# A change to a kernel

A Trainium2 kernel in raw Bass. Each change is traced through the code before it is run; then its result is given, and at the end why.

## The inputs

From the reference program:

~~~python
kernel_name = 'mk_flamingo_gated_d1_seqx_r2_82c4ff'
~~~

The reference program's inputs, by name, type and shape:

~~~text
x: float32 [2, 2048, 512]
ctx_1024: float32 [2, 128, 512]
mask_BxSxS2_bk0: bool [2, 2048, 128]
g_xattn: float32 [1]
g_ffn: float32 [1]
L0_xattn_Wq: float32 [512, 512]
L0_xattn_Wkv: float32 [512, 1024]
L0_xattn_Wproj: float32 [512, 512]
L0_xattn_bproj: float32 [512]
L0_ffn_W: float32 [32, 512, 512]
L0_ffn_b: float32 [32, 512]
L0_ffn_ids: int32 [8]
L0_ffn_weights: float32 [8]
~~~

## The kernel

This version passes the check below. Parts that the changes do not touch are left out, as marked.

~~~python
from contextlib import ExitStack
import numpy as np
import concourse.bass as bass
from concourse import mybir
def flamingo_program(nc, x, ctx_in, mask, g_attn, g_ffn, wq, wkv, wproj, bproj, ffn_w, ffn_b, ids,
                     weights, const, neg, out):
    F32, F32R, BF16, U8 = mybir.dt.float32, mybir.dt.float32r, mybir.dt.bfloat16, mybir.dt.uint8
    ALU, ACT, AX = mybir.AluOpType, mybir.ActivationFunctionType, mybir.AxisListType
    P = 128
    B, N, C = x.shape
    M = ctx_in.shape[1]
    H = 16
    D = C // H
    SCALE = float(D) ** -0.5
    EPS = 1e-5
    KB = C // P
    HG = P // D
    T = 4
    TOK = T * P
    CHUNKS = B * N // TOK
    KROWS = 3 * D + 2
    NK = ids.shape[0]
    HROW = H * 2
    assert M == P and HG == 4 and KB == 4 and B == 2
    REP = 16 * 3 * HG
    ROWS = 32
# ... lines 27 to 31 left out
    with ctx:
        def sb(name, shape, dt, where=ctx):
            return where.enter_context(nc.sbuf_tensor(name, shape, dt))
        def sem(name):
            return ctx.enter_context(nc.semaphore(name))
        with ExitStack() as early:
            wkv_raw = sb("wkv_raw", [P, KB, 2 * C], F32, early)
            wq_raw = sb("wq_raw", [P, KB, C], F32, early)
            wp_raw = sb("wp_raw", [P, KB, C], F32, early)
        q_stack = sb("q_stack", [P, H, TOK], F32R)
        with ExitStack() as early:
            ctx_sb = sb("ctx_sb", [P, B, C], F32, early)
            ctx_t = sb("ctx_t", [P, KB, B * M], F32, early)
        with ExitStack() as early:
            q_hi = sb("q_hi", [P, KB, TOK], F32R, early)
            q_lo = sb("q_lo", [P, KB, TOK], F32R, early)
        probs = sb("probs", [P, 2 * HG, TOK], F32)
        with ExitStack() as early:
            w_raw = [sb(f"w_raw{i}", [P, KB, C], F32, early) for i in range(2)]
        lhs_hi = sb("lhs_hi", [P, KB, TOK], F32R)
        lhs_lo = sb("lhs_lo", [P, KB, TOK], F32R)
        with ExitStack() as early:
            w_acc = sb("w_acc", [P, KB, C], F32, early)
        scratch = sb("scratch", [P, T, C], F32)
        recip, newton, o_full = scratch[:, 0:2, :], scratch[:, 2, :], scratch[:, 3, :]
        xn_hi = sb("xn_hi", [P, KB, TOK], F32R)
        xn_lo = sb("xn_lo", [P, KB, TOK], F32R)
        xin = sb("xin", [P, T, C], F32)
        xres = [sb(f"xres{i}", [P, T, C], F32) for i in range(2)]
        wq_hi = sb("wq_hi", [P, KB, C], F32R)
        wq_lo = sb("wq_lo", [P, KB, C], F32R)
        wp_hi = sb("wp_hi", [P, KB, C], F32R)
# ... lines 64 to 71 left out
        bias_p = sb("bias_p", [P, C], F32)
        bias_f = sb("bias_f", [P, C], F32)
        b_raw = [sb(f"b_raw{i}", [P, C], F32) for i in range(2)]
        ident_sb = sb("ident_sb", [P, P], F32)
        ident = ident_sb[:]
        select = sb("select", [P, KB, P], F32R)
        neg_ident = sb("neg_ident", [P, P], BF16)
# ... lines 79 to 82 left out
        ident_bf = sb("ident_bf", [P, P], BF16)
        gates = sb("gates", [P, 2], F32)
        tanh_g = sb("tanh_g", [P, 2], F32)
        neg_tg = sb("neg_tg", [P, 1], F32)
        mix = sb("mix", [P, NK], F32)
# ... lines 88 to 101 left out
        pack = sb("pack", [P, T, 4 * H], F32)
        pack_t = sb("pack_t", [2 * HROW, TOK], F32R)
        bank = [ctx.enter_context(nc.psum_tensor(f"bank{i}", [P, TOK], F32)) for i in range(8)]
        s_const, s_gates, s_ctx = sem("const_in"), sem("gates_in"), sem("ctx_in")
        s_wkv, s_wq, s_wp = sem("wkv_in"), sem("wq_in"), sem("wp_in")
        s_w, s_wmix = [sem("w_in0"), sem("w_in1")], sem("w_mixed")
        x_in, res_in = sem("x_in"), [sem("res_in0"), sem("res_in1")]
        mask_in = sem("mask_in")
        setup_v, setup_a, setup_p = sem("setup_v"), sem("setup_a"), sem("setup_p")
        s_tanh, s_ctxt_mm, s_ctxt = sem("tanh_ready"), sem("ctx_t_mm"), sem("ctx_t_ready")
        s_kv_mm, s_khi, s_klo, s_v = sem("kv_mm"), sem("k_hi_ready"), sem("k_lo_ready"), sem("v_ready")
        s_kst, s_kdiag, s_kones = sem("k_stack_in"), sem("k_diag_ready"), sem("k_ones_ready")
        s_wqs, s_wph, s_wpl = sem("wq_split"), sem("wp_hi_ready"), sem("wp_lo_ready")
# ... lines 115 to 119 left out
        mx_mm, mx_read = sem("mx_mm"), sem("mx_read")
# ... lines 121 to 125 left out
        nt_ready, o_ready = sem("nt_ready"), sem("o_ready")
        oh_ready, ol_ready = sem("oh_ready"), sem("ol_ready")
# ... lines 128 to 136 left out
        def wait_apart(engine, signal, value):
            engine.wait_ge(signal, value)
            engine.sem_inc(passed)
        def in_steps(engine, step):
            with engine.Fori(0, (CHUNKS - 2) // 2) as i:
                step(2 * i, i, 0, 2)
                step(2 * i + 1, i, 1, 2)
            step(CHUNKS - 2, (CHUNKS - 2) // 2, 0, 1)
            step(CHUNKS - 1, (CHUNKS - 2) // 2, 1, 0)
        def chunk_of(view, i, b, after):
            n = (b + after) % 2
            c = i + (b + after) // 2
            if isinstance(c, int):
                return view[n, c]
            return view[n, bass.ds(c, 1)].rearrange("o p t d -> (o p) t d")
        @block.sync
        def _(sp):
            def load_x(c, i, b, after):
                if not (isinstance(c, int) and c == 0):
                    wait_apart(sp, xt_mm, 4 * c)
                sp.dma_start(xin[:], chunk_of(x_v, i, b, after)).then_inc(x_in, 16)
            def load_res(i, b):
                sp.dma_start(xres[b][:], chunk_of(x_v, i, b, 0)).then_inc(res_in[b], 16)
            def load_mask(c, i, b, after):
                if not (isinstance(c, int) and c == 0):
                    wait_apart(sp, mask_ready, c)
                sp.dma_start(mask_u8[:], chunk_of(mask_v, i, b, after)).then_inc(mask_in, 16)
            def copy_q(c):
                sp.wait_ge(qh_ready, 4 * c + 4)
                sp.wait_ge(ql_ready, 4 * c + 4)
                stack = q_stack[:].bitcast(F32).rearrange("p (g h) n -> p g h n", h=HG)
                for block_no, part in enumerate((q_hi, q_lo, q_hi)):
                    for h in range(HG):
                        sp.dma_start(stack[D * block_no:D * block_no + D, :, h, :],
                                     part[D * h:D * h + D, :, :].bitcast(F32)).then_inc(q_copied, 16)
            def copy_max(c):
                sp.wait_ge(pack_ready, c + 1)
                for r in range(2):
                    sp.dma_start(q_stack[3 * D + r:3 * D + r + 1, :, :].bitcast(F32),
                                 pack_t[r * H:r * H + H, :].bitcast(F32)).then_inc(max_copied, 16)
            load_x(0, 0, 0, 0)
            sp.dma_start(ident_sb[:], const[:, 0:P]).then_inc(s_const, 16)
            sp.dma_start(b_raw[0][:], const[:, P:]).then_inc(s_const, 16)
            sp.dma_start(ctx_sb[:], ctx_in.rearrange("b p d -> p b d")).then_inc(s_ctx, 16)
            sp.dma_start(wkv_raw[:], wkv.rearrange("(k p) n -> p k n", p=P)).then_inc(s_wkv, 16)
            sp.dma_start(wq_raw[:], wq.rearrange("(k p) n -> p k n", p=P)).then_inc(s_wq, 16)
            load_mask(0, 0, 0, 0)
            sp.dma_start(neg_ident[:], neg[:, 0:P]).then_inc(s_const, 16)
            sp.dma_start(ident_bf[:], neg[:, P:2 * P]).then_inc(s_const, 16)
            sp.dma_start(gates[:, 0:1], g_attn.partition_broadcast(P)).then_inc(s_gates, 16)
            sp.dma_start(gates[:, 1:2], g_ffn.partition_broadcast(P)).then_inc(s_gates, 16)
            sp.dma_start(mix[:], weights.partition_broadcast(P)).then_inc(s_gates, 16)
            sp.dma_start(bias_p[:], bproj.partition_broadcast(P)).then_inc(s_gates, 16)
            sp.dma_start(wp_raw[:], wproj.rearrange("(k p) n -> p k n", p=P)).then_inc(s_wp, 16)
            def load_adapter(k):
                a = sp.value_load(ids[k:k + 1].unsqueeze(0), min_val=0, max_val=ffn_w.shape[0] - 1)
                if k >= 2:
                    sp.wait_ge(s_wmix, 2 * (k - 1))
                sp.dma_start(w_raw[k % 2][:], ffn_v[bass.ds(a, 1)].rearrange(
                    "o p t d -> (o p) t d")).then_inc(s_w[k % 2], 16)
                sp.dma_start(b_raw[k % 2][:], ffn_b[bass.ds(a, 1), :].rearrange(
                    "o d -> (o d)").partition_broadcast(P)).then_inc(s_w[k % 2], 16)
            load_x(1, 0, 1, 0)
            load_res(0, 0)
            load_res(0, 1)
            sp.wait_ge(s_khi, KB)
            sp.wait_ge(s_klo, KB)
            stack = k_stack[:].bitcast(F32).rearrange("p b (g h) m -> p (b g) h m", h=HG)
            for block_no, part in enumerate((k_hi, k_hi, k_lo)):
                for h in range(HG):
                    sp.dma_start(stack[D * block_no:D * block_no + D, :, h, :],
                                 part[D * h:D * h + D, :, :].bitcast(F32)).then_inc(s_kst, 16)
            sp.wait_ge(setup_v, 1)
            load_adapter(0)
            load_adapter(1)
            copy_q(0)
            copy_max(0)
            for k in range(2, NK):
                load_adapter(k)
            def step(s, i, b, ahead):
                if ahead >= 2:
                    load_x(s + 2, i, b, 2)
                if ahead >= 1:
                    load_mask(s + 1, i, b, 1)
                    copy_q(s + 1)
                    copy_max(s + 1)
                for t in range(T):
                    wait_apart(sp, upper_read, 4 * s + 5 + t)
                    sp.dma_start(chunk_of(out_v, i, b, 0)[:, t, :], xres[b][:, t, :]).then_inc(stored, 16)
                if ahead >= 2:
                    wait_apart(sp, stored, 64 * s + 64)
                    sp.dma_start(xres[b][:], chunk_of(x_v, i, b, 2)).then_inc(res_in[b], 16)
# ... lines 229 to 231 left out
        def _(pool):
            def convert_mask(c):
                if not (isinstance(c, int) and c == 0):
                    pool.wait_ge(maskt_mm, c)
                wait_apart(pool, mask_in, 16 * c + 16)
                nc.gpsimd.tensor_copy(mask_bf[:], mask_u8[:]).then_inc(mask_ready, 1)
            def norm1(c):
                pool.wait_ge(stat1, 6 * c + 6)
                nc.gpsimd.tensor_tensor(rs1[:], ve1[:], m_half[:], ALU.pow).then_inc(rstd1, 1)
                wait_apart(pool, rstd1, c + 1)
                for t in range(T):
                    nc.gpsimd.tensor_scalar(xin[:, t, :], xin[:, t, :], nm1[:, t:t + 1],
                                            rs1[:, t:t + 1], ALU.add, ALU.mult).then_inc(xn_ready, 1)
            nc.gpsimd.memset(m_half[:], -0.5).then_inc(setup_p, 1)
            nc.gpsimd.memset(ones[:], 1.0).then_inc(setup_p, 1)
            nc.gpsimd.memset(k_diag[:].bitcast(F32), 0.0).then_inc(setup_p, 1)
            pool.wait_ge(setup_p, 3)
            norm1(0)
            convert_mask(0)
            norm1(1)
            def step(s, i, b, ahead):
                if ahead >= 1:
                    convert_mask(s + 1)
                pool.wait_ge(res_in[b], 16 * i + 16)
                if b == 0:
                    pool.wait_ge(setup_v, 4)
                nc.gpsimd.tensor_tensor(xres[b][:], xres[b][:], bias_p[:].unsqueeze(1).to_broadcast(
                    [P, T, C]), ALU.add).then_inc(res_ready, 1)
                for g in range(KB):
                    wait_apart(pool, o_ready, 4 * s + g + 1)
                    nc.gpsimd.tensor_copy(lhs_hi[:, g, :], o_full).then_inc(oh_ready, 1)
                if ahead >= 2:
                    norm1(s + 2)
                for t in range(T):
                    pool.wait_ge(stat2, 12 * s + 3 * t + 3)
                    nc.gpsimd.tensor_tensor(rs2[:, t:t + 1], ve2[:, t:t + 1], m_half[:, t:t + 1],
                                            ALU.pow).then_inc(rstd2, 1)
                    wait_apart(pool, rstd2, 4 * s + t + 1)
                    nc.gpsimd.tensor_scalar(scratch[:, t, :], xres[b][:, t, :], nm2[:, t:t + 1],
                                            rs2[:, t:t + 1], ALU.add, ALU.mult).then_inc(h_ready, 1)
                for t in range(T):
                    pool.wait_ge(h_ready, 4 * s + t + 1)
                    nc.gpsimd.tensor_tensor(xres[b][:, t, :], xres[b][:, t, :], bias_f[:],
                                            ALU.add).then_inc(x1b_ready, 1)
            in_steps(pool, step)
        @block.scalar
        def _(act):
            def xt_high(c):
                for t in range(T):
                    act.wait_ge(xt_mm, 4 * c + t + 1)
                    nc.scalar.copy(xn_hi[:, :, t * P:t * P + P],
                                   bank[t][:].rearrange("p (k n) -> p k n", k=KB)).then_inc(xt_hi, 1)
            def q_high(c):
                for g in range(KB):
                    act.wait_ge(q_mm, 4 * c + g + 1)
                    nc.scalar.copy(q_hi[:, g, :], bank[g][:]).then_inc(qh_ready, 1)
            def pad_exponential(c):
                act.wait_ge(m_neg, c + 1)
                nc.scalar.activation(pad_exp[:], max_neg[:], ACT.Exp, scale=SCALE).then_inc(m_pad, 1)
            def move_pack(c):
                act.wait_ge(pack_mm, c + 1)
                nc.scalar.copy(pack_t[:], bank[0][0:2 * HROW, :]).then_inc(pack_ready, 1)
            def move_mask(c):
                act.wait_ge(maskt_mm, c + 1)
                nc.scalar.copy(mask_t[:], bank[1][:].bitcast(BF16)[:, 0:TOK]).then_inc(maskt_ready, 1)
            act.wait_ge(s_gates, 64)
            nc.scalar.activation(tanh_g[:], gates[:], ACT.Tanh).then_inc(s_tanh, 1)
            nc.scalar.preload_act_table_set("natural_log_exp_and_others")
            xt_high(0)
            for b in range(B):
                act.wait_ge(s_ctxt_mm, b + 1)
                nc.scalar.copy(ctx_t[:, :, b * M:b * M + M],
                               bank[4 + b][:].rearrange("p (k n) -> p k n", k=KB)).then_inc(s_ctxt, 1)
            act.wait_ge(s_wq, 16)
            nc.scalar.copy(wq_hi[:], wq_raw[:]).then_inc(s_wqs, 1)
            for g in range(KB):
                act.wait_ge(s_kv_mm, g + 1)
                nc.scalar.copy(k_hi[:].rearrange("p (b g) m -> p g b m", b=B)[:, g],
                               bank[g][:, 0:B * M].rearrange("p (b m) -> p b m", b=B)).then_inc(s_khi, 1)
            for b in range(B):
                act.wait_ge(s_kv_mm, KB + b + 1)
                nc.scalar.copy(v_sb[:, b, :], bank[6 + b][:]).then_inc(s_v, 1)
            act.wait_ge(setup_v, 5)
            nc.scalar.copy(wp_hi[:], wp_raw[:]).then_inc(s_wph, 1)
            q_high(0)
            pad_exponential(0)
            xt_high(1)
            move_pack(0)
            move_mask(0)
            for k in range(KB):
                act.wait_ge(s_wft_mm, k + 1)
                nc.scalar.copy(wf_hi[:, k, :], bank[4 + k][:]).then_inc(s_wf, 1)
            def step(s, i, b, ahead):
                def exponentials(g):
                    for h in range(HG * g, HG * g + HG):
                        act.wait_ge(st_mm, 16 * s + h + 1)
                        if h % HG == 0 and g >= 2:
                            act.wait_ge(u_mm, 4 * s + g - 1)
                        nc.scalar.activation(probs[:, h % (2 * HG), :], bank[h % HG][:], ACT.Exp,
                                             scale=SCALE).then_inc(exp_ready, 1)
                def reciprocal(g):
                    act.wait_ge(z_mm, 4 * s + g + 1)
                    if g >= 2:
                        act.wait_ge(o_ready, 4 * s + g - 1)
                    nc.scalar.activation(recip[:, g % 2, :], bank[5 + 2 * (g % 2)][:],
                                         ACT.Ln).then_inc(ln_ready, 1)
                    act.wait_ge(ln_ready, 4 * s + g + 1)
                    nc.scalar.activation(recip[:, g % 2, :], recip[:, g % 2, :], ACT.Exp,
                                         scale=-1.0).then_inc(rc_ready, 1)
                exponentials(0)
                exponentials(1)
                reciprocal(0)
                exponentials(2)
                reciprocal(1)
                exponentials(3)
                reciprocal(2)
                reciprocal(3)
                if ahead >= 1:
                    q_high(s + 1)
                    pad_exponential(s + 1)
                if ahead >= 2:
                    xt_high(s + 2)
                def high(t):
                    act.wait_ge(ht_mm, 4 * s + t + 1)
                    nc.scalar.copy(lhs_hi[:, :, t * P:t * P + P],
                                   bank[4 + t][:].rearrange("p (k n) -> p k n", k=KB)).then_inc(ht_hi, 1)
                for t in range(T):
                    high(t)
                if ahead >= 1:
                    move_pack(s + 1)
                    move_mask(s + 1)
            in_steps(act, step)
        @block.vector
        def _(dve):
            def stats1(c):
                dve.wait_ge(x_in, 16 * c + 16)
                if not (isinstance(c, int) and c == 0):
                    dve.wait_ge(xn_ready, 4 * c)
                for t in range(T):
                    nc.vector.bn_stats(bn1[:, t, :], xin[:, t, :]).then_inc(stat1, 1)
                wait_apart(dve, stat1, 6 * c + 4)
                for t in range(T):
                    last = nc.vector.bn_aggr(mv1[:, t, :], bn1[:, t, :])
                last.then_inc(stat1, 1)
                dve.wait_ge(stat1, 6 * c + 5)
                nc.vector.tensor_scalar(nm1[:], mv1[:, :, 0], -1.0, None, ALU.mult)
                nc.vector.tensor_scalar(ve1[:], mv1[:, :, 1], EPS, None, ALU.add).then_inc(stat1, 1)
            def xt_low(c):
                for t in range(T):
                    dve.wait_ge(xt_hi, 4 * c + t + 1)
                    part = slice(t * P, t * P + P)
                    nc.vector.tensor_tensor(xn_lo[:, :, part], bank[t][:].rearrange("p (k n) -> p k n", k=KB),
                                            xn_hi[:, :, part].bitcast(F32), ALU.subtract).then_inc(xt_lo, 1)
            def q_low(c):
                for g in range(KB):
                    dve.wait_ge(qh_ready, 4 * c + g + 1)
                    nc.vector.tensor_tensor(q_lo[:, g, :], bank[g][:], q_hi[:, g, :].bitcast(F32),
                                            ALU.subtract).then_inc(ql_ready, 1)
            def read_max(c, t):
                for g in range(KB):
                    dve.wait_ge(mx_mm, 16 * c + 4 * t + g + 1)
                    nc.vector.tensor_reduce(max_raw[:, t, HG * g:HG * g + HG],
                                            bank[g][:].rearrange("p (h m) -> p h m", h=HG),
                                            AX.X, ALU.max).then_inc(mx_read, 1)
            def pack_max(c):
                dve.wait_ge(mx_read, 16 * c + 16)
                nc.vector.tensor_scalar(max_neg[:], max_raw[:], -1.0, 0.0, ALU.mult,
                                        ALU.min).then_inc(m_neg, 1)
                dve.wait_ge(m_neg, c + 1)
                high, low = pack[:, :, 0:H], pack[:, :, H:2 * H]
                nc.vector.tensor_copy(high.bitcast(F32R), max_neg[:]).then_inc(m_pack, 1)
                dve.wait_ge(m_pack, 4 * c + 1)
                nc.vector.tensor_tensor(low.bitcast(F32R), max_neg[:], high, ALU.subtract).then_inc(m_pack, 1)
                dve.wait_ge(m_pad, c + 1)
                high, low = pack[:, :, 2 * H:3 * H], pack[:, :, 3 * H:4 * H]
                nc.vector.tensor_copy(high.bitcast(F32R), pad_exp[:]).then_inc(m_pack, 1)
                dve.wait_ge(m_pack, 4 * c + 3)
                nc.vector.tensor_tensor(low.bitcast(F32R), pad_exp[:], high, ALU.subtract).then_inc(m_pack, 1)
            nc.vector.memset(k_stack[3 * D:4 * D, :, :, :].bitcast(F32), 1.0).then_inc(s_kones, 1)
            stats1(0)
            dve.wait_ge(s_const, 64)
            nc.vector.tensor_copy(select[:].rearrange("p k n -> p (k n)"), b_raw[0][:]).then_inc(setup_v, 1)
            dve.wait_ge(s_tanh, 1)
            nc.vector.tensor_scalar(neg_tg[:], tanh_g[:, 0:1], -1.0, None, ALU.mult).then_inc(setup_v, 1)
            nc.vector.tensor_scalar(mix[:], mix[:], tanh_g[:, 1:2], None, ALU.mult).then_inc(setup_v, 1)
            nc.vector.tensor_scalar(bias_p[:], bias_p[:], tanh_g[:, 0:1], None, ALU.mult).then_inc(setup_v, 1)
            xt_low(0)
            stats1(1)
            dve.wait_ge(s_wqs, 1)
            nc.vector.tensor_tensor(wq_lo[:], wq_raw[:], wq_hi[:].bitcast(F32), ALU.subtract).then_inc(s_wqs, 1)
            dve.wait_ge(setup_p, 3)
            for g in range(KB):
                dve.wait_ge(s_khi, g + 1)
                nc.vector.tensor_tensor(k_lo[:].rearrange("p (b g) m -> p g b m", b=B)[:, g],
                                        bank[g][:, 0:B * M].rearrange("p (b m) -> p b m", b=B),
                                        k_hi[:].bitcast(F32).rearrange("p (b g) m -> p g b m", b=B)[:, g],
                                        ALU.subtract).then_inc(s_klo, 1)
            for h in range(HG):
                rows = slice(D * h, D * h + D)
                last = nc.vector.tensor_copy(k_diag[rows, :, h * M:h * M + M], k_hi[rows, :, :].bitcast(F32))
            last.then_inc(s_kdiag, 1)
            dve.wait_ge(s_wp, 16)
            dve.wait_ge(setup_v, 2)
            nc.vector.tensor_scalar(wp_raw[:], wp_raw[:], neg_tg[:], None, ALU.mult).then_inc(setup_v, 1)
            dve.wait_ge(s_wph, 1)
            nc.vector.tensor_tensor(wp_lo[:], wp_raw[:], wp_hi[:].bitcast(F32), ALU.subtract).then_inc(s_wpl, 1)
            q_low(0)
            for t in range(T):
                read_max(0, t)
            pack_max(0)
            xt_low(1)
            for k in range(NK):
                dve.wait_ge(s_w[k % 2], 32 * (k // 2) + 32)
                if k == 0:
                    dve.wait_ge(setup_v, 3)
                    nc.vector.tensor_scalar(w_acc[:], w_raw[0][:], mix[:, 0:1], None, ALU.mult).then_inc(s_wmix, 1)
                    nc.vector.tensor_scalar(bias_f[:], b_raw[0][:], mix[:, 0:1], None, ALU.mult).then_inc(s_wmix, 1)
                else:
                    dve.wait_ge(s_wmix, 2 * k)
                    flat = lambda a: a[:].rearrange("p k n -> p (k n)")
                    nc.vector.scalar_tensor_tensor(out=flat(w_acc), in0=flat(w_raw[k % 2]), scalar=mix[:, k:k + 1],
                                                   in1=flat(w_acc), op0=ALU.mult, op1=ALU.add).then_inc(s_wmix, 1)
                    nc.vector.scalar_tensor_tensor(out=bias_f[:], in0=b_raw[k % 2][:], scalar=mix[:, k:k + 1],
                                                   in1=bias_f[:], op0=ALU.mult, op1=ALU.add).then_inc(s_wmix, 1)
            for k in range(KB):
                dve.wait_ge(s_wf, k + 1)
                nc.vector.tensor_tensor(wf_lo[:, k, :], bank[4 + k][:], wf_hi[:, k, :].bitcast(F32),
                                        ALU.subtract).then_inc(upper_read, 1)
            def step(s, i, b, ahead):
                def newton_step(g):
                    z, u = bank[5 + 2 * (g % 2)], bank[4 + 2 * (g % 2)]
                    r = recip[:, g % 2, :]
                    dve.wait_ge(rc_ready, 4 * s + g + 1)
                    nc.vector.tensor_tensor(newton, z[:], r, ALU.mult).then_inc(nt_ready, 1)
                    dve.wait_ge(nt_ready, 8 * s + 2 * g + 1)
                    nc.vector.scalar_tensor_tensor(out=r, in0=newton, scalar=2.0, in1=r,
                                                   op0=ALU.subtract, op1=ALU.mult).then_inc(nt_ready, 1)
                    dve.wait_ge(nt_ready, 8 * s + 2 * g + 2)
                    dve.wait_ge(u_mm, 4 * s + g + 1)
                    nc.vector.tensor_tensor(o_full, u[:], r, ALU.mult).then_inc(o_ready, 1)
                    dve.wait_ge(oh_ready, 4 * s + g + 1)
                    nc.vector.tensor_tensor(lhs_lo[:, g, :], o_full, lhs_hi[:, g, :].bitcast(F32),
                                            ALU.subtract).then_inc(ol_ready, 1)
                for g in range(KB):
                    newton_step(g)
                if ahead >= 2:
                    stats1(s + 2)
                if ahead >= 1:
                    q_low(s + 1)
                dve.wait_ge(res_ready, s + 1)
                for t in range(T):
                    dve.wait_ge(pj_mm, 4 * s + t + 1)
                    nc.vector.tensor_tensor(xres[b][:, t, :], bank[4 + t][:], xres[b][:, t, :],
                                            ALU.add).then_inc(x1_ready, 1)
                    dve.wait_ge(x1_ready, 4 * s + t + 1)
                    nc.vector.bn_stats(bn2[:, t, :], xres[b][:, t, :]).then_inc(stat2, 1)
                    wait_apart(dve, stat2, 12 * s + 3 * t + 1)
                    nc.vector.bn_aggr(mv2[:, t, :], bn2[:, t, :]).then_inc(stat2, 1)
                    dve.wait_ge(stat2, 12 * s + 3 * t + 2)
                    nc.vector.tensor_scalar(nm2[:, t:t + 1], mv2[:, t, 0:1], -1.0, None, ALU.mult)
                    nc.vector.tensor_scalar(ve2[:, t:t + 1], mv2[:, t, 1:2], EPS, None,
                                            ALU.add).then_inc(stat2, 1)
                    if ahead >= 1:
                        read_max(s + 1, t)
                if ahead >= 1:
                    pack_max(s + 1)
                if ahead >= 2:
                    xt_low(s + 2)
                for t in range(T):
                    dve.wait_ge(ht_hi, 4 * s + t + 1)
                    part = slice(t * P, t * P + P)
                    nc.vector.tensor_tensor(lhs_lo[:, :, part], bank[4 + t][:].rearrange("p (k n) -> p k n", k=KB),
                                            lhs_hi[:, :, part].bitcast(F32), ALU.subtract).then_inc(ht_lo, 1)
                for t in range(T):
                    dve.wait_ge(ff_mm, 4 * s + t + 1)
                    dve.wait_ge(x1b_ready, 4 * s + t + 1)
                    nc.vector.tensor_tensor(xres[b][:, t, :], bank[4 + t][:], xres[b][:, t, :],
                                            ALU.add).then_inc(upper_read, 1)
            in_steps(dve, step)
        @block.tensor
        def _(pe):
            mm = nc.tensor.matmul
            def split_product(dst, lhs_h, lhs_l, rhs_h, rhs_l):
                for k in range(KB):
                    mm(dst, lhs_h(k), rhs_h(k), start=(k == 0), stop=False)
                    mm(dst, lhs_h(k), rhs_l(k), start=False, stop=False)
                    last = mm(dst, lhs_l(k), rhs_h(k), start=False, stop=(k == KB - 1))
                return last
            def transpose_x(c, first_bank_wait):
                for t in range(T):
                    first_bank_wait(t)
                    pe.wait_ge(xn_ready, 4 * c + t + 1)
                    for k in range(KB):
                        last = nc.tensor.transpose(bank[t][:, k * P:k * P + P], xin[:, t, k * P:k * P + P], ident)
                    last.then_inc(xt_mm, 1)
            def queries(c):
                pe.wait_ge(xt_hi, 4 * c + 4)
                pe.wait_ge(xt_lo, 4 * c + 4)
                for g in range(KB):
                    cols = slice(g * P, g * P + P)
                    split_product(bank[g][:], lambda k: wq_hi[:, k, cols], lambda k: wq_lo[:, k, cols],
                                  lambda k: xn_hi[:, k, :], lambda k: xn_lo[:, k, :]).then_inc(q_mm, 1)
            def scores_for_max(c, b, t):
                for g in range(KB):
                    if t == 0:
                        pe.wait_ge(ql_ready, 4 * c + g + 1)
                    else:
                        pe.wait_ge(mx_read, 16 * c + 4 * (t - 1) + g + 1)
                    mm(bank[g][:].rearrange("p (h m) -> p h m", h=HG), neg_ident[:],
                       mask_bf[:, t:t + 1, :].to_broadcast([P, HG, M]), start=True, stop=False)
                    mm(bank[g][:], q_hi[:, g, t * P:t * P + P], k_diag[:, b * KB + g, :],
                       start=False, stop=True).then_inc(mx_mm, 1)
            def transpose_pack(c):
                wait_apart(pe, m_pack, 4 * c + 4)
                for t in range(T):
                    last = nc.tensor.transpose(bank[0][0:2 * HROW, t * P:t * P + P], pack[:, t, :], ident)
                last.then_inc(pack_mm, 1)
            def transpose_mask(c):
                for t in range(T):
                    last = nc.tensor.transpose(bank[1][:].bitcast(BF16)[:, t * P:t * P + P], mask_bf[:, t, :],
                                               ident_bf[:])
                last.then_inc(maskt_mm, 1)
            pe.wait_ge(s_const, 64)
            transpose_x(0, lambda t: None)
            pe.wait_ge(s_ctx, 16)
            for b in range(B):
                for k in range(KB):
                    last = nc.tensor.transpose(bank[4 + b][:, k * P:k * P + P], ctx_sb[:, b, k * P:k * P + P], ident)
                last.then_inc(s_ctxt_mm, 1)
            pe.wait_ge(s_wkv, 16)
            pe.wait_ge(s_ctxt, B)
            for g in range(KB):
                pe.wait_ge(xt_lo, g + 1)
                for k in range(KB):
                    last = mm(bank[g][:, 0:B * M], wkv_raw[:, k, g * P:g * P + P], ctx_t[:, k, :],
                              start=(k == 0), stop=(k == KB - 1))
                last.then_inc(s_kv_mm, 1)
            for b in range(B):
                for k in range(KB):
                    last = mm(bank[6 + b][:], ctx_t[:, k, b * M:b * M + M], wkv_raw[:, k, C:2 * C],
                              start=(k == 0), stop=(k == KB - 1))
                last.then_inc(s_kv_mm, 1)
            pe.wait_ge(s_wqs, 2)
            pe.wait_ge(s_klo, KB)
            queries(0)
            pe.wait_ge(s_kdiag, 1)
            pe.wait_ge(mask_ready, 1)
            for t in range(T):
                scores_for_max(0, 0, t)
            transpose_x(1, lambda t: pe.wait_ge(mx_read, 16))
            pe.wait_ge(xt_lo, 8)
            transpose_pack(0)
            transpose_mask(0)
            pe.wait_ge(s_wmix, 2 * NK)
            pe.wait_ge(s_v, B)
            for k in range(KB):
                for o in range(KB):
# ... lines 589 to 592 left out
            pe.wait_ge(s_kones, 1)
            pe.wait_ge(setup_v, 1)
            def step(s, i, b, ahead):
                def scores(g):
                    for h in range(HG * g, HG * g + HG):
                        dst = bank[h % HG][:]
                        if g >= 1:
                            pe.wait_ge(exp_ready, 16 * s + h - HG + 1)
                        mm(dst, neg_ident[:], mask_t[:], start=True, stop=False)
                        mm(dst, k_stack[0:KROWS, b, h, :], q_stack[0:KROWS, h, :], start=False,
                           stop=True).then_inc(st_mm, 1)
# ... lines 604 to 637 left out
                pe.wait_ge(ol_ready, 4 * s + 4)
                pe.wait_ge(s_wpl, 1)
                for t in range(T):
                    part = slice(t * P, t * P + P)
                    split_product(bank[4 + t][:], lambda k: lhs_hi[:, k, part], lambda k: lhs_lo[:, k, part],
                                  lambda k: wp_hi[:, k, :], lambda k: wp_lo[:, k, :]).then_inc(pj_mm, 1)
                    if ahead >= 1:
                        scores_for_max(s + 1, 1 - b, t)
                if ahead >= 2:
                    transpose_x(s + 2, lambda t: pe.wait_ge(mx_read, 16 * s + 32) if t == 0 else None)
                def transpose_h(t):
                    pe.wait_ge(h_ready, 4 * s + t + 1)
                    for k in range(KB):
                        last = nc.tensor.transpose(bank[4 + t][:, k * P:k * P + P], scratch[:, t, k * P:k * P + P],
                                                   ident)
                    last.then_inc(ht_mm, 1)
                def ffn(t):
                    part = slice(t * P, t * P + P)
                    pe.wait_ge(ht_lo, 4 * s + t + 1)
                    split_product(bank[4 + t][:], lambda k: lhs_hi[:, k, part], lambda k: lhs_lo[:, k, part],
                                  lambda k: wf_hi[:, k, :], lambda k: wf_lo[:, k, :]).then_inc(ff_mm, 1)
                for t in range(3):
                    transpose_h(t)
                ffn(0)
                transpose_h(3)
                if ahead >= 1:
                    if ahead >= 2:
# ... lines 665 to 670 left out
_INS = ['x', 'ctx_1024', 'mask_BxSxS2_bk0', 'g_xattn', 'g_ffn', 'L0_xattn_Wq', 'L0_xattn_Wkv',
        'L0_xattn_Wproj', 'L0_xattn_bproj', 'L0_ffn_W', 'L0_ffn_b', 'L0_ffn_ids', 'L0_ffn_weights']
def kernel(**inputs):
# ... lines 674 to 678 left out
    def add(name, a):
        arrays[name] = a
        args.append(nc.dram_tensor(name, a.shape, mybir.dt.from_np(a.dtype), kind="ExternalInput").ap())
# ... lines 682 to 685 left out
    const = np.zeros((p, p + groups * p), np.float32)
# ... lines 687 to 692 left out
    neg = np.concatenate([np.eye(p) * -1e38, np.eye(p)], axis=1).astype(ml_dtypes.bfloat16)
    add("const_bf16", neg)
    shape = inputs['x'].shape
    args.append(nc.dram_tensor("out_0", shape, mybir.dt.float32, kind="ExternalOutput").ap())
# ... lines 697 to 700 left out
~~~

## The check

Each version is built for the chip and then run in the instruction-level simulator with its race detector on. The run must end, and the outputs must be finite and agree with the reference within bounds. A version can fail by a data race, a semaphore race, a deadlock, NaN or inf, wrong values, a read of memory that it has not written, or a refusal by the build. The simulator fills memory that was never written with NaN and refuses most reads of bytes that still belong to an earlier tile.

## Change 1, to the kernel above

~~~diff
--- before.py
+++ after.py
@@ -102,7 +102,7 @@
         pack = sb("pack", [P, T, 4 * H], F32)
         pack_t = sb("pack_t", [2 * HROW, TOK], F32R)
         bank = [ctx.enter_context(nc.psum_tensor(f"bank{i}", [P, TOK], F32)) for i in range(8)]
-        s_const, s_gates, s_ctx = sem("const_in"), sem("gates_in"), sem("ctx_in")
+        s_ident, s_const, s_gates, s_ctx = sem("ident_in"), sem("const_in"), sem("gates_in"), sem("ctx_in")
         s_wkv, s_wq, s_wp = sem("wkv_in"), sem("wq_in"), sem("wp_in")
         s_w, s_wmix = [sem("w_in0"), sem("w_in1")], sem("w_mixed")
         x_in, res_in = sem("x_in"), [sem("res_in0"), sem("res_in1")]
@@ -174,20 +174,6 @@
                 for r in range(2):
                     sp.dma_start(q_stack[3 * D + r:3 * D + r + 1, :, :].bitcast(F32),
                                  pack_t[r * H:r * H + H, :].bitcast(F32)).then_inc(max_copied, 16)
-            load_x(0, 0, 0, 0)
-            sp.dma_start(ident_sb[:], const[:, 0:P]).then_inc(s_const, 16)
-            sp.dma_start(b_raw[0][:], const[:, P:]).then_inc(s_const, 16)
-            sp.dma_start(ctx_sb[:], ctx_in.rearrange("b p d -> p b d")).then_inc(s_ctx, 16)
-            sp.dma_start(wkv_raw[:], wkv.rearrange("(k p) n -> p k n", p=P)).then_inc(s_wkv, 16)
-            sp.dma_start(wq_raw[:], wq.rearrange("(k p) n -> p k n", p=P)).then_inc(s_wq, 16)
-            load_mask(0, 0, 0, 0)
-            sp.dma_start(neg_ident[:], neg[:, 0:P]).then_inc(s_const, 16)
-            sp.dma_start(ident_bf[:], neg[:, P:2 * P]).then_inc(s_const, 16)
-            sp.dma_start(gates[:, 0:1], g_attn.partition_broadcast(P)).then_inc(s_gates, 16)
-            sp.dma_start(gates[:, 1:2], g_ffn.partition_broadcast(P)).then_inc(s_gates, 16)
-            sp.dma_start(mix[:], weights.partition_broadcast(P)).then_inc(s_gates, 16)
-            sp.dma_start(bias_p[:], bproj.partition_broadcast(P)).then_inc(s_gates, 16)
-            sp.dma_start(wp_raw[:], wproj.rearrange("(k p) n -> p k n", p=P)).then_inc(s_wp, 16)
             def load_adapter(k):
                 a = sp.value_load(ids[k:k + 1].unsqueeze(0), min_val=0, max_val=ffn_w.shape[0] - 1)
                 if k >= 2:
@@ -196,9 +182,25 @@
                     "o p t d -> (o p) t d")).then_inc(s_w[k % 2], 16)
                 sp.dma_start(b_raw[k % 2][:], ffn_b[bass.ds(a, 1), :].rearrange(
                     "o d -> (o d)").partition_broadcast(P)).then_inc(s_w[k % 2], 16)
+            sp.dma_start(ident_sb[:], const[:, 0:P]).then_inc(s_ident, 16)
+            sp.dma_start(ctx_sb[:], ctx_in.rearrange("b p d -> p b d")).then_inc(s_ctx, 16)
+            load_x(0, 0, 0, 0)
+            sp.dma_start(wkv_raw[:], wkv.rearrange("(k p) n -> p k n", p=P)).then_inc(s_wkv, 16)
+            sp.dma_start(wq_raw[:], wq.rearrange("(k p) n -> p k n", p=P)).then_inc(s_wq, 16)
+            sp.dma_start(gates[:, 0:1], g_attn.partition_broadcast(P)).then_inc(s_gates, 16)
+            sp.dma_start(gates[:, 1:2], g_ffn.partition_broadcast(P)).then_inc(s_gates, 16)
+            sp.dma_start(mix[:], weights.partition_broadcast(P)).then_inc(s_gates, 16)
+            sp.dma_start(bias_p[:], bproj.partition_broadcast(P)).then_inc(s_gates, 16)
+            sp.dma_start(b_raw[0][:], const[:, P:]).then_inc(s_const, 16)
+            load_mask(0, 0, 0, 0)
+            sp.dma_start(neg_ident[:], neg[:, 0:P]).then_inc(s_const, 16)
+            sp.dma_start(ident_bf[:], neg[:, P:2 * P]).then_inc(s_const, 16)
+            sp.wait_ge(setup_v, 1)
+            load_adapter(0)
             load_x(1, 0, 1, 0)
-            load_res(0, 0)
-            load_res(0, 1)
+            load_adapter(1)
+            sp.dma_start(wp_raw[:], wproj.rearrange("(k p) n -> p k n", p=P)).then_inc(s_wp, 16)
+            load_adapter(2)
             sp.wait_ge(s_khi, KB)
             sp.wait_ge(s_klo, KB)
             stack = k_stack[:].bitcast(F32).rearrange("p b (g h) m -> p (b g) h m", h=HG)
@@ -206,18 +208,19 @@
                 for h in range(HG):
                     sp.dma_start(stack[D * block_no:D * block_no + D, :, h, :],
                                  part[D * h:D * h + D, :, :].bitcast(F32)).then_inc(s_kst, 16)
-            sp.wait_ge(setup_v, 1)
-            load_adapter(0)
-            load_adapter(1)
+            for k in range(3, 6):
+                load_adapter(k)
             copy_q(0)
+            load_adapter(6)
+            load_adapter(7)
+            load_res(0, 0)
+            load_res(0, 1)
             copy_max(0)
-            for k in range(2, NK):
-                load_adapter(k)
             def step(s, i, b, ahead):
+                if ahead >= 1:
+                    load_mask(s + 1, i, b, 1)
                 if ahead >= 2:
                     load_x(s + 2, i, b, 2)
-                if ahead >= 1:
-                    load_mask(s + 1, i, b, 1)
                     copy_q(s + 1)
                     copy_max(s + 1)
                 for t in range(T):
@@ -250,16 +253,13 @@
             convert_mask(0)
             norm1(1)
             def step(s, i, b, ahead):
-                if ahead >= 1:
-                    convert_mask(s + 1)
                 pool.wait_ge(res_in[b], 16 * i + 16)
                 if b == 0:
                     pool.wait_ge(setup_v, 4)
                 nc.gpsimd.tensor_tensor(xres[b][:], xres[b][:], bias_p[:].unsqueeze(1).to_broadcast(
                     [P, T, C]), ALU.add).then_inc(res_ready, 1)
-                for g in range(KB):
-                    wait_apart(pool, o_ready, 4 * s + g + 1)
-                    nc.gpsimd.tensor_copy(lhs_hi[:, g, :], o_full).then_inc(oh_ready, 1)
+                if ahead >= 1:
+                    convert_mask(s + 1)
                 if ahead >= 2:
                     norm1(s + 2)
                 for t in range(T):
@@ -297,25 +297,25 @@
             act.wait_ge(s_gates, 64)
             nc.scalar.activation(tanh_g[:], gates[:], ACT.Tanh).then_inc(s_tanh, 1)
             nc.scalar.preload_act_table_set("natural_log_exp_and_others")
-            xt_high(0)
             for b in range(B):
                 act.wait_ge(s_ctxt_mm, b + 1)
                 nc.scalar.copy(ctx_t[:, :, b * M:b * M + M],
                                bank[4 + b][:].rearrange("p (k n) -> p k n", k=KB)).then_inc(s_ctxt, 1)
+            xt_high(0)
             act.wait_ge(s_wq, 16)
             nc.scalar.copy(wq_hi[:], wq_raw[:]).then_inc(s_wqs, 1)
             for g in range(KB):
                 act.wait_ge(s_kv_mm, g + 1)
                 nc.scalar.copy(k_hi[:].rearrange("p (b g) m -> p g b m", b=B)[:, g],
                                bank[g][:, 0:B * M].rearrange("p (b m) -> p b m", b=B)).then_inc(s_khi, 1)
+            q_high(0)
             for b in range(B):
                 act.wait_ge(s_kv_mm, KB + b + 1)
                 nc.scalar.copy(v_sb[:, b, :], bank[6 + b][:]).then_inc(s_v, 1)
+            pad_exponential(0)
+            xt_high(1)
             act.wait_ge(setup_v, 5)
             nc.scalar.copy(wp_hi[:], wp_raw[:]).then_inc(s_wph, 1)
-            q_high(0)
-            pad_exponential(0)
-            xt_high(1)
             move_pack(0)
             move_mask(0)
             for k in range(KB):
@@ -348,15 +348,17 @@
                 reciprocal(3)
                 if ahead >= 1:
                     q_high(s + 1)
-                    pad_exponential(s + 1)
-                if ahead >= 2:
-                    xt_high(s + 2)
                 def high(t):
                     act.wait_ge(ht_mm, 4 * s + t + 1)
                     nc.scalar.copy(lhs_hi[:, :, t * P:t * P + P],
                                    bank[4 + t][:].rearrange("p (k n) -> p k n", k=KB)).then_inc(ht_hi, 1)
-                for t in range(T):
+                for t in range(3):
                     high(t)
+                if ahead >= 1:
+                    pad_exponential(s + 1)
+                if ahead >= 2:
+                    xt_high(s + 2)
+                high(3)
                 if ahead >= 1:
                     move_pack(s + 1)
                     move_mask(s + 1)
@@ -407,18 +409,31 @@
                 nc.vector.tensor_copy(high.bitcast(F32R), pad_exp[:]).then_inc(m_pack, 1)
                 dve.wait_ge(m_pack, 4 * c + 3)
                 nc.vector.tensor_tensor(low.bitcast(F32R), pad_exp[:], high, ALU.subtract).then_inc(m_pack, 1)
+            def mix_adapter(k):
+                dve.wait_ge(s_w[k % 2], 32 * (k // 2) + 32)
+                if k == 0:
+                    dve.wait_ge(setup_v, 3)
+                    nc.vector.tensor_scalar(w_acc[:], w_raw[0][:], mix[:, 0:1], None, ALU.mult).then_inc(s_wmix, 1)
+                    nc.vector.tensor_scalar(bias_f[:], b_raw[0][:], mix[:, 0:1], None, ALU.mult).then_inc(s_wmix, 1)
+                    return
+                dve.wait_ge(s_wmix, 2 * k)
+                flat = lambda a: a[:].rearrange("p k n -> p (k n)")
+                nc.vector.scalar_tensor_tensor(out=flat(w_acc), in0=flat(w_raw[k % 2]), scalar=mix[:, k:k + 1],
+                                               in1=flat(w_acc), op0=ALU.mult, op1=ALU.add).then_inc(s_wmix, 1)
+                nc.vector.scalar_tensor_tensor(out=bias_f[:], in0=b_raw[k % 2][:], scalar=mix[:, k:k + 1],
+                                               in1=bias_f[:], op0=ALU.mult, op1=ALU.add).then_inc(s_wmix, 1)
             nc.vector.memset(k_stack[3 * D:4 * D, :, :, :].bitcast(F32), 1.0).then_inc(s_kones, 1)
             stats1(0)
-            dve.wait_ge(s_const, 64)
+            dve.wait_ge(s_const, 16)
             nc.vector.tensor_copy(select[:].rearrange("p k n -> p (k n)"), b_raw[0][:]).then_inc(setup_v, 1)
             dve.wait_ge(s_tanh, 1)
             nc.vector.tensor_scalar(neg_tg[:], tanh_g[:, 0:1], -1.0, None, ALU.mult).then_inc(setup_v, 1)
             nc.vector.tensor_scalar(mix[:], mix[:], tanh_g[:, 1:2], None, ALU.mult).then_inc(setup_v, 1)
             nc.vector.tensor_scalar(bias_p[:], bias_p[:], tanh_g[:, 0:1], None, ALU.mult).then_inc(setup_v, 1)
             xt_low(0)
-            stats1(1)
             dve.wait_ge(s_wqs, 1)
             nc.vector.tensor_tensor(wq_lo[:], wq_raw[:], wq_hi[:].bitcast(F32), ALU.subtract).then_inc(s_wqs, 1)
+            mix_adapter(0)
             dve.wait_ge(setup_p, 3)
             for g in range(KB):
                 dve.wait_ge(s_khi, g + 1)
@@ -430,29 +445,26 @@
                 rows = slice(D * h, D * h + D)
                 last = nc.vector.tensor_copy(k_diag[rows, :, h * M:h * M + M], k_hi[rows, :, :].bitcast(F32))
             last.then_inc(s_kdiag, 1)
+            mix_adapter(1)
+            mix_adapter(2)
+            q_low(0)
+            read_max(0, 0)
+            mix_adapter(3)
+            read_max(0, 1)
+            mix_adapter(4)
+            read_max(0, 2)
+            mix_adapter(5)
+            read_max(0, 3)
+            pack_max(0)
+            stats1(1)
+            mix_adapter(6)
+            xt_low(1)
+            mix_adapter(7)
             dve.wait_ge(s_wp, 16)
             dve.wait_ge(setup_v, 2)
             nc.vector.tensor_scalar(wp_raw[:], wp_raw[:], neg_tg[:], None, ALU.mult).then_inc(setup_v, 1)
             dve.wait_ge(s_wph, 1)
             nc.vector.tensor_tensor(wp_lo[:], wp_raw[:], wp_hi[:].bitcast(F32), ALU.subtract).then_inc(s_wpl, 1)
-            q_low(0)
-            for t in range(T):
-                read_max(0, t)
-            pack_max(0)
-            xt_low(1)
-            for k in range(NK):
-                dve.wait_ge(s_w[k % 2], 32 * (k // 2) + 32)
-                if k == 0:
-                    dve.wait_ge(setup_v, 3)
-                    nc.vector.tensor_scalar(w_acc[:], w_raw[0][:], mix[:, 0:1], None, ALU.mult).then_inc(s_wmix, 1)
-                    nc.vector.tensor_scalar(bias_f[:], b_raw[0][:], mix[:, 0:1], None, ALU.mult).then_inc(s_wmix, 1)
-                else:
-                    dve.wait_ge(s_wmix, 2 * k)
-                    flat = lambda a: a[:].rearrange("p k n -> p (k n)")
-                    nc.vector.scalar_tensor_tensor(out=flat(w_acc), in0=flat(w_raw[k % 2]), scalar=mix[:, k:k + 1],
-                                                   in1=flat(w_acc), op0=ALU.mult, op1=ALU.add).then_inc(s_wmix, 1)
-                    nc.vector.scalar_tensor_tensor(out=bias_f[:], in0=b_raw[k % 2][:], scalar=mix[:, k:k + 1],
-                                                   in1=bias_f[:], op0=ALU.mult, op1=ALU.add).then_inc(s_wmix, 1)
             for k in range(KB):
                 dve.wait_ge(s_wf, k + 1)
                 nc.vector.tensor_tensor(wf_lo[:, k, :], bank[4 + k][:], wf_hi[:, k, :].bitcast(F32),
@@ -469,6 +481,8 @@
                     dve.wait_ge(nt_ready, 8 * s + 2 * g + 2)
                     dve.wait_ge(u_mm, 4 * s + g + 1)
                     nc.vector.tensor_tensor(o_full, u[:], r, ALU.mult).then_inc(o_ready, 1)
+                    dve.wait_ge(o_ready, 4 * s + g + 1)
+                    nc.vector.tensor_copy(lhs_hi[:, g, :], o_full).then_inc(oh_ready, 1)
                     dve.wait_ge(oh_ready, 4 * s + g + 1)
                     nc.vector.tensor_tensor(lhs_lo[:, g, :], o_full, lhs_hi[:, g, :].bitcast(F32),
                                             ALU.subtract).then_inc(ol_ready, 1)
@@ -493,15 +507,18 @@
                                             ALU.add).then_inc(stat2, 1)
                     if ahead >= 1:
                         read_max(s + 1, t)
-                if ahead >= 1:
-                    pack_max(s + 1)
-                if ahead >= 2:
-                    xt_low(s + 2)
-                for t in range(T):
+                def h_low(t):
                     dve.wait_ge(ht_hi, 4 * s + t + 1)
                     part = slice(t * P, t * P + P)
                     nc.vector.tensor_tensor(lhs_lo[:, :, part], bank[4 + t][:].rearrange("p (k n) -> p k n", k=KB),
                                             lhs_hi[:, :, part].bitcast(F32), ALU.subtract).then_inc(ht_lo, 1)
+                for t in range(3):
+                    h_low(t)
+                if ahead >= 1:
+                    pack_max(s + 1)
+                if ahead >= 2:
+                    xt_low(s + 2)
+                h_low(3)
                 for t in range(T):
                     dve.wait_ge(ff_mm, 4 * s + t + 1)
                     dve.wait_ge(x1b_ready, 4 * s + t + 1)
@@ -551,13 +568,13 @@
                     last = nc.tensor.transpose(bank[1][:].bitcast(BF16)[:, t * P:t * P + P], mask_bf[:, t, :],
                                                ident_bf[:])
                 last.then_inc(maskt_mm, 1)
-            pe.wait_ge(s_const, 64)
-            transpose_x(0, lambda t: None)
+            pe.wait_ge(s_ident, 16)
             pe.wait_ge(s_ctx, 16)
             for b in range(B):
                 for k in range(KB):
                     last = nc.tensor.transpose(bank[4 + b][:, k * P:k * P + P], ctx_sb[:, b, k * P:k * P + P], ident)
                 last.then_inc(s_ctxt_mm, 1)
+            transpose_x(0, lambda t: None)
             pe.wait_ge(s_wkv, 16)
             pe.wait_ge(s_ctxt, B)
             for g in range(KB):
@@ -566,19 +583,24 @@
                     last = mm(bank[g][:, 0:B * M], wkv_raw[:, k, g * P:g * P + P], ctx_t[:, k, :],
                               start=(k == 0), stop=(k == KB - 1))
                 last.then_inc(s_kv_mm, 1)
-            for b in range(B):
+            pe.wait_ge(s_wqs, 2)
+            pe.wait_ge(s_klo, KB)
+            queries(0)
+            def values(b):
                 for k in range(KB):
                     last = mm(bank[6 + b][:], ctx_t[:, k, b * M:b * M + M], wkv_raw[:, k, C:2 * C],
                               start=(k == 0), stop=(k == KB - 1))
                 last.then_inc(s_kv_mm, 1)
-            pe.wait_ge(s_wqs, 2)
-            pe.wait_ge(s_klo, KB)
-            queries(0)
             pe.wait_ge(s_kdiag, 1)
+            pe.wait_ge(s_const, 48)
             pe.wait_ge(mask_ready, 1)
-            for t in range(T):
-                scores_for_max(0, 0, t)
-            transpose_x(1, lambda t: pe.wait_ge(mx_read, 16))
+            scores_for_max(0, 0, 0)
+            values(0)
+            scores_for_max(0, 0, 1)
+            values(1)
+            scores_for_max(0, 0, 2)
+            scores_for_max(0, 0, 3)
+            transpose_x(1, lambda t: pe.wait_ge(mx_read, 13 + t))
             pe.wait_ge(xt_lo, 8)
             transpose_pack(0)
             transpose_mask(0)
@@ -643,8 +665,6 @@
                                   lambda k: wp_hi[:, k, :], lambda k: wp_lo[:, k, :]).then_inc(pj_mm, 1)
                     if ahead >= 1:
                         scores_for_max(s + 1, 1 - b, t)
-                if ahead >= 2:
-                    transpose_x(s + 2, lambda t: pe.wait_ge(mx_read, 16 * s + 32) if t == 0 else None)
                 def transpose_h(t):
                     pe.wait_ge(h_ready, 4 * s + t + 1)
                     for k in range(KB):
@@ -658,6 +678,8 @@
                                   lambda k: wf_hi[:, k, :], lambda k: wf_lo[:, k, :]).then_inc(ff_mm, 1)
                 for t in range(3):
                     transpose_h(t)
+                if ahead >= 2:
+                    transpose_x(s + 2, lambda t: pe.wait_ge(mx_read, 16 * s + 29 + t))
                 ffn(0)
                 transpose_h(3)
                 if ahead >= 1:
~~~

### Trace

1. The hunks in the diff's order.
   - Semaphores: `s_ident` is new. `s_const` keeps three DMAs: `b_raw[0]`, `neg_ident`, `ident_bf`.
   - sync setup: loads are reordered. `load_adapter(0..2)` moves ahead of the k_stack copies, 3 to 5 go before `copy_q(0)`, 6 and 7 after it. The `wp_raw` load is later.
   - sync step: the `ahead >= 1` line before `copy_q`/`copy_max` is gone.
   - gpsimd: the `lhs_hi` copy leaves and `convert_mask` moves behind the residual add.
   - scalar: `xt_high(0)`, `q_high(0)`, the `wp_hi` copy, `pad_exponential` and `high(3)` move.
   - vector: `mix_adapter`, `s_const` at 16, the `wp_raw` work last, the `lhs_hi` copy added, `h_low` split.
   - tensor: context transposes come first; `values(b)` follows `queries(0)` and sits between the maximum products; `transpose_x` waits per bank and moves in the step.

2. New name `s_ident`. Its one increment is `ident_sb` with `.then_inc(s_ident, 16)`, and the tensor queue has `pe.wait_ge(s_ident, 16)`. One DMA, full count: the identity has landed before the first transpose. This closes.

3. `s_const`. The sync queue issues `b_raw[0]` (+16), then `load_mask(0, ...)`, which has no wait for c = 0, then `neg_ident` (+16) and `ident_bf` (+16). Only afterwards comes `sp.wait_ge(setup_v, 1)`. The vector queue has `dve.wait_ge(s_const, 16)` and then `tensor_copy(select..., b_raw[0][:])`. Can a different increment meet 16? All three DMAs can be in flight before vector passes the wait. The Trainium skill's DMA page says that each DMA's 16 comes from up to 16 engines finishing independently, and that two in-flight DMAs sharing a semaphore can meet a wait before the first has landed. For example, 10 from `b_raw[0]` and 6 from `neg_ident` give 16. No wait separates the three issues. The old value 64 was the total of four DMAs and had one meaning; 16 of a possible 48 does not. The finding stands: the wait is ambiguous, and the read of `b_raw[0]` behind it is unprotected.

4. The tensor queue's `pe.wait_ge(s_const, 48)` is the total of all three DMAs and precedes the first use of `neg_ident`. `ident_bf` is used later by `transpose_mask`. This wait is sound.

5. Shared SBUF bytes. Each `early` stack closes before the next allocation. Per partition, `wkv_raw` is 4*1024*4 = 16 KiB, `wq_raw` 8 KiB and `wp_raw` 8 KiB: offsets 0 to 32 KiB from the start of this run. `q_stack` is 16*512*4 = 32 KiB on the same bytes. `ctx_sb` and `ctx_t` are 4 KiB each at 32 to 40 KiB; `q_hi` takes 32 to 40 and `q_lo` 40 to 48. `probs` follows at 32 to 48, `w_raw` and the lhs pair share 48 to 64, and `w_acc` and `scratch` share 64 to 72.

6. Does `wp_raw` survive until its use? Vector scales it after `mix_adapter(7)`, which waits for adapter 7's DMA, and that DMA is issued after `copy_q(0)`. `copy_q(0)` waits only for `qh_ready` 4 and `ql_ready` 4, and writes partitions 0 to 95 of all 16 heads. Heads 12 to 15 are bytes 24 to 32 KiB, which is `wp_raw`. Nothing on sync waits for `s_wp` either, but the load is issued before the head copies. Vector then scales bytes that `copy_q` has written over. That is an overwrite: the projection weights are lost.

7. `values(b)` reads `ctx_t` and `wkv_raw[:, k, C:2 * C]`. It follows `scores_for_max(0, 0, 0)`, which waits for `ql_ready` 1 to 4. By then `q_high(0)` has written all of `q_hi`, and groups 2 and 3 cover `ctx_t` (36 to 40 KiB). That order is chained, so the bytes that `values(b)` reads hold query data in place of the transposed context. Meanwhile `copy_q(0)` may write over `wkv_raw` during the products: an unordered pair.

8. Setup progress. `load_adapter(0)` needs `setup_v` 1, `load_x(1)` needs `xt_mm` 4, and `load_adapter(2)` needs `s_wmix` 2 from `mix_adapter(0)`, which runs before the k_lo loop and needs no k_stack copy. `load_adapter(5)` needs 8, met by `mix_adapter(3)` behind `read_max(0, 0)`. `copy_q(0)` is not needed by these. `load_adapter(7)` needs 12, given by `mix_adapter(5)` after `read_max(0, 2)`. `xt_high(1)` precedes the `setup_v` 5 wait on scalar, and vector reaches 5 later. No cycle appears in setup.

9. Per-bank `transpose_x(1)`: `mx_read` 13 + t is the read of bank t by `read_max(0, 3)`. In the step, 16*s + 29 + t is 16*(s+1) + 13 + t, the same bank. This closes.

10. sync step. With ahead = 1 at s = CHUNKS-2, `load_mask` runs but `copy_q(CHUNKS-1)` and `copy_max(CHUNKS-1)` do not, since both now stand under `if ahead >= 2:`. The last chunk therefore has no fresh `q_stack`. The waits on `q_copied` and `max_copied` are in left-out lines, so whether this ends as a hang or as stale queries cannot be read; it comes near the end either way.

11. The vector copy into `lhs_hi` waits for `o_ready` at 4*s+g+1 and the subtraction waits for `oh_ready`, one increment per group. It writes F32R from FP32 in SBUF on vector. Gpsimd's `scratch` write in the normalisation still waits for `stat2`, which vector produces after all newton steps, so dropping gpsimd's `o_ready` wait does not expose `o_full`.

12. Weighing. Several independent faults are present. Earliest is the `s_const` wait at 16, met near the start of vector's program while three unordered DMAs share the count. The overlap of `copy_q(0)` with `wkv_raw` is a data race, and `wp_raw` is overwritten before its use. The overwritten `ctx_t` is a further fault, and the missing last head copies come last. The forecast is failure, most likely reported first as the ambiguous semaphore wait, with the data race as the nearest alternative.

Verdict before the run: it fails with a semaphore race (chance of passing: 2 in 100).

### Result

The version failed with a semaphore race.

~~~text
SemaphoreRace: DVE (I-1248) waits for semaphore $101 const_in >= 16, which can be met by SP (I-61) (incremented it to 16) and also by SP (I-64) (incremented it to 48): on hardware the wait may pass after either.
~~~

## Trying a fix

Step 3 found it: DVE's wait on const_in >= 16, meant for SP's b_raw[0] load (I-61), can also be met with I-64, which brings it to 48. That load needs its own semaphore. Steps 6, 7 and 10 name further faults, mended too.

~~~diff
--- before.py
+++ after.py
@@ -104,4 +104,5 @@
         bank = [ctx.enter_context(nc.psum_tensor(f"bank{i}", [P, TOK], F32)) for i in range(8)]
         s_ident, s_const, s_gates, s_ctx = sem("ident_in"), sem("const_in"), sem("gates_in"), sem("ctx_in")
+        s_select = sem("select_in")
         s_wkv, s_wq, s_wp = sem("wkv_in"), sem("wq_in"), sem("wp_in")
         s_w, s_wmix = [sem("w_in0"), sem("w_in1")], sem("w_mixed")
@@ -192,5 +193,5 @@
             sp.dma_start(mix[:], weights.partition_broadcast(P)).then_inc(s_gates, 16)
             sp.dma_start(bias_p[:], bproj.partition_broadcast(P)).then_inc(s_gates, 16)
-            sp.dma_start(b_raw[0][:], const[:, P:]).then_inc(s_const, 16)
+            sp.dma_start(b_raw[0][:], const[:, P:]).then_inc(s_select, 16)
             load_mask(0, 0, 0, 0)
             sp.dma_start(neg_ident[:], neg[:, 0:P]).then_inc(s_const, 16)
@@ -211,9 +212,10 @@
             for k in range(3, 6):
                 load_adapter(k)
-            copy_q(0)
             load_adapter(6)
             load_adapter(7)
             load_res(0, 0)
             load_res(0, 1)
+            sp.wait_ge(s_wpl, 1)
+            copy_q(0)
             copy_max(0)
             def step(s, i, b, ahead):
@@ -222,4 +224,5 @@
                 if ahead >= 2:
                     load_x(s + 2, i, b, 2)
+                if ahead >= 1:
                     copy_q(s + 1)
                     copy_max(s + 1)
@@ -425,5 +428,5 @@
             nc.vector.memset(k_stack[3 * D:4 * D, :, :, :].bitcast(F32), 1.0).then_inc(s_kones, 1)
             stats1(0)
-            dve.wait_ge(s_const, 16)
+            dve.wait_ge(s_select, 16)
             nc.vector.tensor_copy(select[:].rearrange("p k n -> p (k n)"), b_raw[0][:]).then_inc(setup_v, 1)
             dve.wait_ge(s_tanh, 1)
@@ -584,19 +587,17 @@
                               start=(k == 0), stop=(k == KB - 1))
                 last.then_inc(s_kv_mm, 1)
-            pe.wait_ge(s_wqs, 2)
-            pe.wait_ge(s_klo, KB)
-            queries(0)
-            def values(b):
+            for b in range(B):
                 for k in range(KB):
                     last = mm(bank[6 + b][:], ctx_t[:, k, b * M:b * M + M], wkv_raw[:, k, C:2 * C],
                               start=(k == 0), stop=(k == KB - 1))
                 last.then_inc(s_kv_mm, 1)
+            pe.wait_ge(s_wqs, 2)
+            pe.wait_ge(s_klo, KB)
+            queries(0)
             pe.wait_ge(s_kdiag, 1)
-            pe.wait_ge(s_const, 48)
+            pe.wait_ge(s_const, 32)
             pe.wait_ge(mask_ready, 1)
             scores_for_max(0, 0, 0)
-            values(0)
             scores_for_max(0, 0, 1)
-            values(1)
             scores_for_max(0, 0, 2)
             scores_for_max(0, 0, 3)
~~~

One DMA now feeds select_in, and 32 is the whole of const_in. The value products precede the queries that release q_hi and copy_q(0); copy_q(0) also waits for s_wpl, with adapters 6 and 7 issued first, so no cycle arises. The last chunk gets its copies. The left-out tensor waits, written for the old place of transpose_x, and one more semaphore are the remaining risks; a pass is likelier than not. Chance of passing: 77 in 100.

The patched version passed the check.

The patched version passed, so no race, deadlock or wrong value remains in the simulator; it was not run on a chip. The new semaphore cures the reported fault. The other mends ran only together with it, so none is proven alone. The patch gives up `values(b)` between the maximum products, and `copy_q(0)` now waits for the `wp_raw` work. The opposite order, with `copy_q(0)` ended before the `wp_raw` load, would not do: the load would then overwrite heads 12 to 15 of `q_stack` before the scores read them. That the left-out tensor waits suit the moved `transpose_x` was a guess.

## Why change 1 failed

The deciding rule is that a partial count on a semaphore shared by DMAs in flight identifies none of them. The check reports it, and the Trainium skill's DMA page gives the mechanism in step 3. In the earlier kernel the vector queue waited for 64, the total of all four DMAs then on `s_const`. By that page a chip would be harmed too: `select` could be copied from bytes that have not yet landed. That outcome is not run.

The trace in hindsight. The forecast of failure was right, and so was the fault that it expected to be reported first. Step 3 decided it.

The other faults named, in steps 6, 7 and 10, follow from printed lines, but the run of change 1 stopped at the semaphore, and the patched version mended them together with it. No run shows any of them alone. Step 10 left its ending open because of left-out lines, and the results do not settle it.

To carry over. When a wait on a semaphore shared by several DMAs uses a partial count, check that every increment it does not count is ordered after the wait or after the increments that it counts. If one is ordered after neither, one cure is to give the early load its own semaphore and recount the remaining total.
